# A change to a kernel

A Trainium2 kernel in raw Bass. Each change is traced through the code before it is run; then its result is given, and at the end why.

## The inputs

The reference program's inputs, by name, type and shape:

~~~text
x: float32 [8, 256, 1024]
ctx_4096: float32 [8, 256, 1024]
pos_BxS2: int32 [8, 256]
mask_BxSxS2_ik0: int32 [8, 256, 256]
L0_xattn_Wq: float32 [1024, 4096]
L0_xattn_Wk: float32 [1024, 1024]
L0_xattn_Wv: float32 [1024, 1024]
L0_xattn_Wo: float32 [4096, 1024]
L0_ffn_qweight: int32 [128, 1024]
L0_ffn_qzeros: int32 [8, 128]
L0_ffn_scales: float32 [8, 1024]
L0_ffn_bias: float32 [1024]
~~~

## The kernel

This version passes the check below. Parts that the changes do not touch are left out, as marked.

~~~python
from contextlib import ExitStack
import numpy as np
import concourse.bass as bass
from concourse import mybir
ALU = mybir.AluOpType
ACT = mybir.ActivationFunctionType
F32 = mybir.dt.float32
F32R = mybir.dt.float32r
I32 = mybir.dt.int32
U8 = mybir.dt.uint8
AX = mybir.AxisListType
P = 128
E = 1024
KT = E // P
B, S = 8, 256
H, KVH, D = 32, 8, 128
HD2 = D // 2
HALVES = 2
HB = B // HALVES
HT = HB * S
TT = HT // P
CT = 512
NW = 512
PAIRS = H // 2
# ... lines 25 to 35 left out
M1, M7, M4, M5, M3, M2, M6 = range(7)
# ... lines 37 to 40 left out
D_M1, D_M2, D_M6, D_M7, D_M4, D_M5, D_M3 = range(7)
D_RIGHT = (4, 5, 1, 2, 3, 0, 6)
KS = KT // 2
# ... lines 44 to 52 left out
def build(nc, x, ctx_t, x_tiles, x_pieces, pos, mask, wq, wk, wv, wo, qweight, qzeros, scales, bias, table, ident, out):
# ... lines 54 to 56 left out
    with ExitStack() as stack:
        def sem(name):
            return stack.enter_context(nc.semaphore(name))
        def dram(name, shape):
            return nc.dram_tensor(name, shape, F32, kind="Internal").ap()
        def sb(name, shape, dt):
            return stack.enter_context(nc.sbuf_tensor(name, shape, dt))
        identity = sb("identity", [P, P], F32)
        xring = [sb(f"xring{i}", [P, E], F32) for i in range(2)]
        wraw = [sb(f"wraw{i}", [P, E], F32) for i in range(2)]
# ... lines 67 to 70 left out
        ln_tmp = sb("ln_tmp", [P, 4, 2 * TT], F32)
# ... lines 72 to 75 left out
        ps = stack.enter_context(nc.psum_tensor("ps", [P, 8, NW], F32))
        with ExitStack() as early:
            def sb_ab(name, shape, dt):
                return early.enter_context(nc.sbuf_tensor(name, shape, dt))
# ... lines 80 to 92 left out
        with ExitStack() as late:
            def sb_c(name, shape, dt):
                return late.enter_context(nc.sbuf_tensor(name, shape, dt))
            a_parts = sb_c("a_parts", [P, 2, 2, E], F32R)
            b_parts = sb_c("b_parts", [P, 2, 2, NW], F32R)
            left_c = sb_c("left_c", [P, KS, E], F32)
            rows = sb_c("rows", [P, 16, E], F32)
            turned = sb_c("turned", [P, 8 * E], F32)
            left_b = sb_c("left_b", [P, KS, E], F32)
            left_m = sb_c("left_m", [P, 2, E], F32)
            bias_rows = sb_c("bias_rows", [P, E], F32)
            spare = sb_c("spare", [P, 8, NW], F32)
            xn = sb_c("xn", [P, 4, E], F32)
# ... lines 106 to 136 left out
        rope_half = [rope_tmp, s_buf[:, 0:2 * NW].rearrange("p (a n) -> p a n", a=2)]
# ... lines 138 to 142 left out
        w_raw = [b[:, :].rearrange("p (k d) -> p k d", k=KT) for b in wraw]
        mask_i = o_buf[:, :, :, :, :].bitcast(I32).rearrange("p a b c k -> p a b c k")
        packed, scale_rows = turned[:, 0:E].bitcast(I32), turned[:, E:2 * E]
        zeros_f = turned[:, 2 * E:3 * E].bitcast(I32)
        w_pair = turned[:, 3 * E:5 * E].rearrange("p (h c) -> p h c", h=2)
        w_sums = turned[:, 5 * E:7 * E].rearrange("p (o c) -> p o c", o=4)
# ... lines 149 to 155 stand in the diff
        x_in = [sem(f"x_in{i}") for i in range(4)]
        raw_in = [sem(f"raw_in{i}") for i in range(2)]
        table_in, rope_in = sem("table_in"), [sem(f"rope_in{c}") for c in range(2)]
# ... lines 159 to 189 left out
        left_hi, left_lo = sem("left_hi"), sem("left_lo")
        right_sum, right_hi, right_lo = sem("right_sum"), sem("right_hi"), sem("right_lo")
        step_done, m_done, m_out = sem("step_done"), sem("m_done"), sem("m_out")
        m_spared, m_added = sem("m_spared"), sem("m_added")
        side_in, main_in = [sem(f"side_in{k}") for k in range(KS)], [sem(f"main_in{k}") for k in range(KS)]
        w_made, w_summed, w_stored = sem("w_made"), sem("w_summed"), sem("w_stored")
        y_act, y_turned = sem("y_act"), sem("y_turned")
# ... lines 197 to 203 stand in the diff
        held = sem("held")
        first_in = [sem(f"first_in{i}") for i in range(2)]
        pool_first = sem("pool_first")
        KH = KT // 2
        block = stack.enter_context(nc.Block())
        def products(eng, dst, left, right, ks, first, last):
            for k in ks:
                lh, ll = left(k)
                rh, rl = right(k)
                eng.matmul(dst, lh, rh, start=(k == first), stop=False)
                eng.matmul(dst, lh, rl, start=False, stop=False)
                mm = eng.matmul(dst, ll, rh, start=False, stop=(k == last))
            return mm
        def hold(eng):
            eng.sem_inc(held, 1)
# ... lines 219 to 224 left out
        def row_tile(r):
            tset, half, bb, qt = r // 8, r // 4 % 2, r // 2 % 2, r % 2
# ... lines 227 to 229 left out
        EVEN, ODD = 0, 8
        M_TO = {M1: ((ODD, 1, ALU.add),),
# ... lines 232 to 236 left out
                M6: ((ODD, 1, ALU.add),)}
# ... lines 238 to 245 left out
        STEPS = 7 * PAIRS
        DENSE_AT = (25, 27, 35, 37, 43, 45, 54, 56)
        SUMS_AT = (28, 38, 46, 57)
# ... lines 249 to 257 stand in the diff
            n = (s - STEPS) // KS + 1
# ... lines 259 to 271 stand in the diff
        def turned_block(tset, kt):
            return y_dram[tset, 4 * kt:4 * kt + 4].rearrange("q i a n -> (q i) (a n)")
        @block.sync
        def _(sp):
# ... lines 276 to 287 left out
            def load_head(i, src):
                if i >= 2:
                    sp.wait_ge(w_lo, i - 1)
                sp.dma_start(w_raw[i % 2], src).then_inc(raw_in[i % 2], 16)
            def load_rows(t):
                if t >= 2:
                    sp.wait_ge(ln_chain, 2 * t - 2)
                sp.dma_start(xring[t % 2][:, :], x_rows[t]).then_inc(x_in[t % 2], 16)
# ... lines 296 to 428 left out
            def attention(G, half, first=False, last=False, switch=False):
                g, nh = (0, 1) if switch else (G - half * 8 + 1, half)
                for u8 in range(UPG):
# ... lines 432 to 441 left out
                    if 0 <= j < 2 and not last:
                        src = wq[(2 * (p + 2) + j) % H] if switch else wq[G * 4 + (2 * par + 4 + j - 32 * half)]
# ... lines 444 to 489 left out
            def load_right(s):
# ... lines 491 to 506 left out
                elif m == M5:
                    sp.dma_start(raw[:, 0:NW], wo[p, 1, :, NW:E]).then_inc(right_in[s % 2], 16)
                else:
                    sp.dma_start(raw[:, 0:NW], wo[p, 0, :, 0:NW]).then_inc(right_in[s % 2], 16)
# ... lines 511 to 517 left out
            for s in range(4, STEPS):
# ... lines 519 to 525 left out
                if s < 20:
                    r = (s - 4 + 8) % 16
                    sp.dma_start(rows[:, r, :], x_rows[row_tile(r)]).then_inc(rows_in[r // 8], 16)
# ... lines 529 to 540 left out
                if s - 5 in SUMS_AT:
# ... lines 542 to 544 left out
                    sp.dma_start(w_dram[k, :, 4, :], w_pair[:, 0, 0:NW]).then_inc(w_stored, 16)
                    sp.dma_start(w_dram[k, :, 5:7, :], w_pair[:, 1, :].rearrange("p (o c) -> p o c", o=2)
                                 ).then_inc(w_stored, 16)
                if 93 <= s < 101:
                    sp.wait_ge(y_turned, 8)
                    j, a0 = (s - 93) // 2, (s - 93) % 2 * 2
                    for a in (a0, a0 + 1):
                        store_turned(sp, 0, 2 * j, 2 * j + 2, a, turned_stored[j])
                if s in (97, 99, 101, 103):
# ... lines 554 to 615 stand in the diff
            pe.wait_ge(pool_first, 1)
            for i in range(10):
                pe.matmul(ps[:, BK_T, 0:P], rope_tmp[:, 0, 0:P], rope_tmp[:, 0, 0:P], start=True, stop=True)
            def kv_bank(k):
# ... lines 620 to 624 left out
                return ps[:, BK_KV[k % 4], :]
# ... lines 626 to 638 left out
            def key_unit(k, head):
# ... lines 640 to 642 left out
                products(pe, kv_bank(k), lambda i: [wq_t[:, head % 2, i, l, :] for l in range(2)],
                         lambda i: [act_v[:, l, i, c * CT:(c + 1) * CT] for l in range(2)],
                         range(KT), 0, KT - 1).then_inc(kv_done, 1)
# ... lines 646 to 760 left out
            for m, (j, c) in enumerate(TILES):
# ... lines 762 to 770 left out
                products(pe, ps[:, BK_Q + m % 2, :], lambda k: [wq_t[:, j, k, l, :] for l in range(2)],
                         lambda k: [act_v[:, l, k, c * CT:(c + 1) * CT] for l in range(2)],
                         range(KT), 0, KT - 1).then_inc(q_done, 1)
# ... lines 774 to 780 left out
            def block_step(m, p, s, slot):
                pe.wait_ge(left_lo, s + 1)
                pe.wait_ge(right_lo, s + 1)
# ... lines 784 to 786 left out
                for i in range(8):
                    if begins:
                        if m > 0:
                            pe.wait_ge(m_out, 8 * (m - 1) + i + 1)
# ... lines 791 to 796 left out
                    lh, ll = [a_parts[:, slot, l, i * P:(i + 1) * P] for l in range(2)]
                    rh, rl = [b_parts[:, slot, l, :] for l in range(2)]
                    dst = ps[:, i, :]
                    pe.matmul(dst, lh, rh, start=(begins and not onto), stop=False, skip_group_check=True)
                    pe.matmul(dst, lh, rl, start=False, stop=False, skip_group_check=True)
                    mm = pe.matmul(dst, ll, rh, start=False, stop=ends, skip_group_check=True)
                    if i == 7:
                        mm.then_inc(step_done, 1)
                    elif ends:
                        mm.then_inc(m_done, 1)
            for m in range(7):
                block_step(m, 0, m * PAIRS, 0)
                with pe.Fori(0, 7) as h:
                    block_step(m, None, h * 2 + (m * PAIRS + 1), 1)
# ... lines 811 to 835 stand in the diff
            for s in range(STEPS, END):
                dense_step(s)
        @block.scalar
        def _(act):
            def ring_hi(item):
                act.wait_ge(c_in[item % 2], (item // 2 + 1) * 16)
                if C_WV1 <= item < C_H1 or item >= C_WV0:
                    a = item - (C_WV1 if item < C_H1 else C_WV0)
                    act.wait_ge(kv_done, V_H0_N0 + TT if item < C_H1 else V_H1_N1 + TT)
                    act.activation(wv_parts[:, 2 * a:2 * a + 2, 0, :], cring_wv[item % 2], ACT.Copy).then_inc(c_hi, 1)
# ... lines 846 to 849 left out
                act.activation(act_v[:, 0, :, t * P:(t + 1) * P], cring[item % 2], ACT.Copy).then_inc(c_hi, 1)
            def head_hi(i, count, freed=None):
# ... lines 852 to 854 left out
                act.activation(wq_t[:, i % 2, :, 0, :], w_raw[i % 2], ACT.Copy).then_inc(w_hi, 1)
            def value_hi(k):
# ... lines 857 to 859 left out
                act.activation(kv_out[k % 4][:, 0, :], ps[:, BK_KV[k % 4], :], ACT.Copy).then_inc(kv_hi, 1)
            def store_unit(k):
                act.wait_ge(kv_lo, k + 1)
                src = kv_out[k % 4].bitcast(F32)
                if is_value(k):
                    t = k % TT
                    n = 1 if V_H0_N1 <= k < K_H1 else 0
                    b, kt = (HB if k >= V_H1_N1 else 0) + t // 2, t % 2
                    dst = v_dram[b, :, kt, :, n * NW:(n + 1) * NW]
                else:
                    half, u = (0, k - K_H0) if k < V_H0_N1 else (1, k - K_H1)
                    dst = k_dram[u // 2, half * 2 + u % 2]
                act.dma_start(dst, src).then_inc(kv_stored[k % 4], 16)
            def key_hi(k, count):
                act.wait_ge(k_sum, count)
                act.wait_ge(kv_stored[k % 4], stores_before(k))
                act.activation(kv_out[k % 4][:, 0, :], rope_half[k % 2][:, 0, :], ACT.Copy, scale=SCALE).then_inc(kv_hi, 1)
# ... lines 877 to 954 left out
            def exponents(G, u8):
                par = u8 % 2
                for j in range(2):
                    act.wait_ge(max_done, G * 16 + (2 * u8 + j + 1))
                    for qt in range(2):
                        e = act.activation(probs[:, par, j, qt, :], score_v[:, par, j, qt * S:(qt + 1) * S], ACT.Exp,
                                           bias=neg_max[:, par, j, qt:qt + 1], scale=-1.0,
# ... lines 962 to 1050 left out
            def product_copied(m, n):
# ... lines 1052 to 1057 left out
                for i in range(8):
                    if i < 7:
                        act.wait_ge(m_done, 7 * m + i + 1)
                    else:
                        act.wait_ge(step_done, (m + 1) * PAIRS)
                    act.activation(spare[:, i, :], ps[:, i, :], ACT.Copy).then_inc(m_spared, 1)
            def root(value, first, n):
# ... lines 1065 to 1072 stand in the diff
                if s % PAIRS == 0:
                    two, n = spared(s // PAIRS - 1)
                    if two:
                        product_copied(s // PAIRS - 1, n)
                if s == 88:
                    root(2, 0, 8)
                if s in EVEN_AT:
                    for r in range(8):
                        if EVEN_AT[r] == s:
                            if r >= 4:
# ... lines 1083 to 1128 stand in the diff
            def ring_lo(item):
                dve.wait_ge(c_hi, item + 2)
                if C_WV1 <= item < C_H1 or item >= C_WV0:
                    a = item - (C_WV1 if item < C_H1 else C_WV0)
                    dst, hi, src = (wv_parts[:, 2 * a:2 * a + 2, 1, :], wv_parts[:, 2 * a:2 * a + 2, 0, :],
                                    cring_wv[item % 2])
                else:
                    t = item % TT if item < TT else item - C_H1
                    dst, hi, src = (act_v[:, 1, :, t * P:(t + 1) * P], act_v[:, 0, :, t * P:(t + 1) * P],
                                    cring[item % 2])
                dve.tensor_tensor(dst, src, hi.bitcast(F32), ALU.subtract).then_inc(c_lo, 1)
            def head_lo(i):
                dve.wait_ge(w_hi, i + 1)
                dve.tensor_tensor(wq_t[:, i % 2, :, 1, :], w_raw[i % 2], wq_t[:, i % 2, :, 0, :].bitcast(F32),
                                  ALU.subtract).then_inc(w_lo, 1)
            def value_lo(k):
                dve.wait_ge(kv_hi, k + 1)
                dve.tensor_tensor(kv_out[k % 4][:, 1, :], ps[:, BK_KV[k % 4], :], kv_out[k % 4][:, 0, :].bitcast(F32),
                                  ALU.subtract).then_inc(kv_lo, 1)
# ... lines 1148 to 1163 left out
            def key_lo(k):
                dve.wait_ge(kv_hi, k + 1)
                dve.scalar_tensor_tensor(kv_out[k % 4][:, 1, :], rope_half[k % 2][:, 0, :], SCALE,
                                         kv_out[k % 4][:, 0, :].bitcast(F32), ALU.mult, ALU.subtract).then_inc(kv_lo, 1)
# ... lines 1168 to 1172 left out
            def inverse_std(which, first, n):
                tiles = slice(first, first + n)
                dve.wait_ge(ln_chain, chain[0])
                for t in range(first, first + n):
                    dve.bn_aggr(mean_var[:, t, :], stats[:, t, :, :]).then_inc(ln_chain, 1)
                chain[0] += n
                dve.wait_ge(ln_chain, chain[0])
                dve.tensor_scalar(ln_tmp[:, 0, tiles], mean_var[:, tiles, 1], EPS, None, ALU.add).then_inc(ln_var, 1)
                dve.wait_ge(ln_root, which + 1)
                y, w, v = ln_tmp[:, 2, tiles], ln_tmp[:, 3, tiles], ln_tmp[:, 0, tiles]
                dve.reciprocal(y, ln_tmp[:, 1, tiles]).then_inc(ln_chain, 1)
                dve.wait_ge(ln_chain, chain[0] + 1)
                dve.tensor_tensor(w, y, y, ALU.mult).then_inc(ln_chain, 1)
                dve.wait_ge(ln_chain, chain[0] + 2)
                dve.tensor_tensor(w, w, v, ALU.mult).then_inc(ln_chain, 1)
                dve.wait_ge(ln_chain, chain[0] + 3)
                dve.tensor_scalar(w, w, -0.5, 1.5, ALU.mult, ALU.add).then_inc(ln_chain, 1)
                dve.wait_ge(ln_chain, chain[0] + 4)
                dve.tensor_tensor(inv_std[:, tiles], y, w, ALU.mult).then_inc(ln_ready, 1)
                chain[0] += 4
                dve.wait_ge(ln_ready, which + 1)
# ... lines 1194 to 1325 left out
            def tail_low(u8):
                for kt in range(2):
                    dve.wait_ge(tail_hi, 2 * (u8 - 4) + kt + 1)
                    bank = (BK_Q if u8 < 7 else BK_S[1]) + kt
                    hi, lo = [probs_t[u8 % 2][:, l, :, kt, :] for l in range(2)]
# ... lines 1331 to 1393 left out
            attention(7, 0, switch=True)
            attention(8, 1, fresh_masks=True)
            with dve.Fori(9, 15) as G:
# ... lines 1397 to 1405 stand in the diff
                        dve.wait_ge(m_done, 7 * m + i + 1)
                    else:
                        dve.wait_ge(step_done, (m + 1) * PAIRS)
                    base, n, op = M_TO[m][0]
                    dst = rows[:, base + i, n * NW:(n + 1) * NW]
                    if op == ALU.add:
                        dve.tensor_tensor(dst, ps[:, i, :], dst, ALU.add).then_inc(m_out, 1)
                    else:
                        dve.tensor_tensor(dst, dst, ps[:, i, :], ALU.subtract).then_inc(m_out, 1)
            def product_again(m, i):
                base, n, op = M_TO[m][1]
                dst = rows[:, base + i, n * NW:(n + 1) * NW]
                dve.tensor_tensor(dst, dst, spare[:, i, :], op).then_inc(m_added, 1)
            def dense_full(i):
# ... lines 1420 to 1425 left out
                dve.tensor_tensor(w, w.bitcast(I32), zeros_f, ALU.subtract).then_inc(dq_step, 1)
                dve.wait_ge(dq_step, 2 * i + 2)
                dve.tensor_tensor(w, w, scale_rows, ALU.mult).then_inc(w_made, 1)
            def mean_scaled(first, n):
                tiles = slice(first, first + n)
                dve.tensor_tensor(ln_tmp[:, 0, tiles], mean_var[:, tiles, 0], inv_std[:, tiles], ALU.mult).then_inc(ln_chain, 1)
                chain[0] += 1
# ... lines 1433 to 1439 stand in the diff
            def row_stats(r):
                tile_stats(r, rows[:, r, :])
# ... lines 1442 to 1447 stand in the diff
                    if m == M1:
                        dve.wait_ge(rows_in[1], 8 * 16)
                    if m == M7:
                        dve.wait_ge(rows_in[0], 8 * 16)
                    product_out(m)
# ... lines 1453 to 1470 left out
                if s == 88:
                    inverse_std(1, 0, 8)
                    mean_scaled(0, 8)
                    dve.wait_ge(w_stored, 12 * 16)
                for r in range(8):
                    if EVEN_AT[r] == s:
                        dve.wait_ge(y_act, r + 1)
                        turn_row(xn[:, r % 4, :], r)
                if s in (93, 94):
# ... lines 1480 to 1559 stand in the diff
                for t in range(TT):
                    i = half * TT + t
                    pool.indirect_dma_start(gathered[:, t, :], None, table,
                                            bass.IndirectOffsetOnAxis(ap=idx[:, i:i + 1], axis=0)).then_inc(table_in, 16)
            def rope_sum(tmp, wait, value, done):
                pool.wait_ge(wait, value)
                pool.tensor_tensor(tmp[:, 0, :], tmp[:, 0, :], tmp[:, 1, :], ALU.add).then_inc(done, 1)
# ... lines 1567 to 1578 left out
            def centre_piece(i):
# ... lines 1580 to 1582 left out
                pool.tensor_tensor(x_pair[i % 4], x_pair[i % 4], mean, ALU.subtract).then_inc(x_centred, 1)
            def centre_tile(t):
                pool.wait_ge(x_in[t % 4], (10 if t % 4 < 2 else 2) * 16 + (t // 4 + 1) * 16)
                mean = moments[0][:, 0, t * P:(t + 1) * P].rearrange("p (a t) -> p a t", a=1).broadcast_to([P, KT, P])
                pool.tensor_tensor(x_tile[t % 4], x_tile[t % 4], mean, ALU.subtract).then_inc(x_centred, 1)
            pool.memset(rope_tmp[:, 0, 0:P], 0.0).then_inc(pool_first, 1)
            pool.wait_ge(c_hi, 2)
            pool.tensor_tensor(act_v[:, 1, KH:KT, 0:P], cring[0][:, KH:KT, :], act_v[:, 0, KH:KT, 0:P].bitcast(F32),
                               ALU.subtract).then_inc(pool_first, 1)
# ... lines 1592 to 1607 left out
            def query_lo(tile, m):
                j, c = tile
                pool.wait_ge(q_hi, m + 1)
                pool.tensor_tensor(q_parts[:, c, j, 1, :], rope_tmp[:, 0, :], q_parts[:, c, j, 0, :].bitcast(F32),
                                   ALU.subtract).then_inc(q_lo, 1)
            def turned_lo(G, u8):
                pool.wait_ge(pt_hi, G * UPG + (u8 + 1))
                hi, lo = [probs_t[u8 % 2][:, l, :, :, :].rearrange("p a k n -> p (a k n)") for l in range(2)]
                pool.tensor_tensor(lo, pt_raw[:, u8 % 2, :], hi.bitcast(F32), ALU.subtract).then_inc(pt_lo, 1)
            def combine(q, slot, part, fresh=False):
                a11, a12, a21, a22 = [o_buf[:, slot, a, j, :] for a in range(2) for j in range(2)]
                if part == 0:
# ... lines 1620 to 1622 left out
                    pool.tensor_tensor(s_sums[:, L_M1, :], a11, a22, ALU.add)
                    pool.tensor_tensor(s_sums[:, L_M7, :], a12, a22, ALU.subtract)
                else:
                    pool.tensor_tensor(s_sums[:, L_M5, :], a11, a12, ALU.add)
                    pool.tensor_tensor(s_sums[:, L_M2, :], a21, a22, ALU.add)
# ... lines 1628 to 1636 stand in the diff
                    return
                pool.wait_ge(right_in[s % 2], rights_in(s))
                one, two = wraw[s % 2][:, 0:NW], wraw[s % 2][:, NW:E]
                if m == M4:
                    one, two = two, one
                pool.tensor_tensor(wraw[s % 2][:, 0:NW], one, two, RIGHT_SUMS[m]).then_inc(right_sum, 1)
# ... lines 1643 to 1670 left out
            def weight_sum(k, j):
# ... lines 1672 to 1678 left out
                pool.tensor_tensor(w_sums[:, j, :], one, two, ALU.subtract).then_inc(w_summed, 1)
            def add_bias(r):
                if r == 0:
                    pool.wait_ge(bias_in, 16)
                pool.tensor_tensor(rows[:, r, :], rows[:, r, :], bias_rows[:, :], ALU.add).then_inc(biased, 1)
            right_summed(2)
            for s in range(2, STEPS):
                step_lo(s)
                if s + 1 < STEPS:
# ... lines 1688 to 1691 left out
                for j in range(4):
                    if s - j in SUMS_AT:
                        weight_sum(SUMS_AT.index(s - j), j)
                if s in BIAS_AT:
# ... lines 1696 to 1728 stand in the diff
    x = np.asarray(inputs["x"])
    tiles = x.reshape(HALVES * TT, P, KT, P)[:TT].transpose(0, 3, 2, 1)
    pieces = x.reshape(HALVES, 2, CT, KT // 2, 2, P)[1].transpose(0, 2, 4, 3, 1).reshape(KT, P, 2, CT)
    laid = {**inputs, "x_tiles": tiles, "x_pieces": pieces}
    a = {name: np.asarray(laid[name]) for name in _INS}
    a["ctx_4096"] = a["ctx_4096"].reshape(HALVES * TT, P, KT, P).transpose(0, 3, 2, 1)
    a["pos_BxS2"] = a["pos_BxS2"].reshape(HALVES * TT, P).T
    a["L0_xattn_Wq"] = a["L0_xattn_Wq"].reshape(KT, P, H, D).transpose(2, 1, 0, 3)
    a["L0_xattn_Wk"] = a["L0_xattn_Wk"].reshape(KT, P, KVH, D).transpose(2, 1, 0, 3)
    a["L0_xattn_Wv"] = a["L0_xattn_Wv"].reshape(KT // 2, 2, P, 2, NW).transpose(3, 0, 2, 1, 4)
# ... lines 1739 to 1753 left out
~~~

## The check

Each version is built for the chip and then run in the instruction-level simulator with its race detector on. The run must end, and the outputs must be finite and agree with the reference within bounds. A version can fail by a data race, a semaphore race, a deadlock, NaN or inf, wrong values, a read of memory that it has not written, or a refusal by the build. The simulator fills memory that was never written with NaN and refuses most reads of bytes that still belong to an earlier tile.

## Change 1, to the kernel above

~~~diff
--- before.py
+++ after.py
@@ -149,7 +149,9 @@
         zero_words = turned[:, 7 * E:7 * E + E // NIB].bitcast(I32)
         turned_v = turned[:, :].rearrange("p (k b r i) -> p r k b i", k=KT, b=4, r=8)
         turned_s = turned[:, :].rearrange("p (q n) -> p q n", q=4 * KT)
-        main = [left_m[:, 0, :], left_m[:, 1, :], xring[0][:, :], xring[1][:, :]]
+        a_flat = a_parts[:, :, :, :].rearrange("p s l c -> p (s l c)")
+        second = [left_m[:, k // 2, k % 2 * NW:(k % 2 + 1) * NW] for k in range(KT // 2)]
+        third = [xring[k // 2][:, k % 2 * NW:(k % 2 + 1) * NW] for k in range(KT // 2)]
         ident_in, pos_in, mask_in = sem("ident_in"), sem("pos_in"), sem("mask_in")
         c_in = [sem(f"c_in{i}") for i in range(2)]
         wv_in = [sem(f"wv_in{i}") for i in range(4)]
@@ -197,7 +199,7 @@
         turned_stored = [sem(f"turned_stored{k}") for k in range(KS)]
         ln_less = sem("ln_less")
         right_more = [sem(f"right_more{i}") for i in range(2)]
-        s1_made, left_summed, c_less = sem("s1_made"), sem("left_summed"), sem("c_less")
+        left_half, left_summed = sem("left_half"), sem("left_summed")
         d_copied, d_out, u_added, biased, biased_v = (sem("d_copied"), sem("d_out"), sem("u_added"), sem("biased"),
                                                       sem("biased_v"))
         z_step, dq_step = sem("z_step"), sem("dq_step")
@@ -249,9 +251,30 @@
         STATS_AT = (82, 83, 84, 85, 86, 86, 87, 87)
         EVEN_AT = (89, 89, 90, 90, 91, 91, 92, 92)
         BIAS_AT = (90, 91, 92, 93, 94, 95)
-        END = STEPS + 7 * KS
+        SET = 7 * KS
+        END = STEPS + 2 * SET
         def dense_part(s):
-            return (s - STEPS) // KS, (s - STEPS) % KS
+            return (s - STEPS) // SET, (s - STEPS) % SET // KS, (s - STEPS) % KS
+        def dense_step_of(g, d, k):
+            return STEPS + g * SET + d * KS + k
+        def out_count(g, d, i):
+            return 24 * g + 4 * (d - 1) + i + 1
+        def sum_count(g, d, k):
+            return 16 * g + {D_M6: 0, D_M7: 4, D_M5: 8, D_M3: 12}[d] + k + 1
+        def added_count(g, d, i):
+            return 12 * g + {D_M7: 0, D_M4: 4, D_M5: 8}[d] + i + 1
+        def part_a(s):
+            j = s % 3
+            return a_flat[:, j * E:(j + 1) * E].rearrange("p (l c) -> p l c", l=2)
+        def part_b(s):
+            j = s % 3
+            return b_parts[:, j, :, :] if j < 2 else a_flat[:, 3 * E:4 * E].rearrange("p (l c) -> p l c", l=2)
+        def bank_of(d, i):
+            return i + (4 if d in (D_M6, D_M5, D_M3) else 0)
+        def y_half(block, k, low):
+            return block[:, k, :].rearrange("p (a r i) -> p a r i", a=4, r=8)[:, :, (0 if low == 0 else 4):(4 if low == 0 else 8), :]
+        def sum_view(x):
+            return x.rearrange("p (a r i) -> p a r i", a=4, r=4)
         def right_slot(s):
             return wraw[s % 2][:, s // 2 % 2 * NW:(s // 2 % 2 + 1) * NW]
         def right_loaded(s):
@@ -259,13 +282,15 @@
             return (right_in[s % 2], rights_in(STEPS - 2 + s % 2) + n * 16) if s % KS < 2 else (right_more[s % 2], n * 16)
         def dense_left(d, k):
             if d == D_M1:
-                return left_c[:, k, :]
-            return left_b[:, k, :] if d == D_M5 else main[k]
-        def bank_ready(eng, d, i):
-            if i < 7:
-                eng.wait_ge(m_done, 7 * (7 + d) + i + 1)
+                return y_half(left_c, k, 0)
+            if d in (D_M2, D_M4):
+                return y_half(left_b, k, 0 if d == D_M2 else 1)
+            return sum_view(second[k] if d in (D_M6, D_M3) else third[k])
+        def bank_ready(eng, g, d, i):
+            if i < 3:
+                eng.wait_ge(m_done, 49 + 3 * (7 * g + d) + i + 1)
             else:
-                eng.wait_ge(step_done, STEPS + (d + 1) * KS)
+                eng.wait_ge(step_done, dense_step_of(g, d, KS - 1) + 1)
         def store_turned(eng, tset, k0, k1, a, done):
             eng.dma_start(y_dram[tset, 4 * k0:4 * k1, :, a, :].rearrange("q i n -> i q n"),
                           turned_s[32 * a:32 * a + 32, 4 * k0:4 * k1]).then_inc(done, 16)
@@ -554,62 +579,52 @@
                     k = (s - 97) // 2
                     sp.wait_ge(turned_stored[k], 4 * 16)
                     sp.dma_start(left_c[:, k, :], turned_block(0, 2 * k)).then_inc(side_in[k], 16)
+                if 104 <= s < 108:
+                    k = s - 104
+                    sp.dma_start(left_b[:, k, :], turned_block(0, 2 * k + 1)).then_inc(main_in[k], 16)
             def dense_right(s):
-                d, k = dense_part(s)
+                _, d, k = dense_part(s)
                 sp.wait_ge(right_lo, s - 1 if s < STEPS + 2 else s - 3)
                 sp.dma_start(right_slot(s), w_dram[k, :, D_RIGHT[d], :]).then_inc(right_loaded(s)[0], 16)
-            def dense_main(s, tset, kt, free):
-                sp.wait_ge(left_lo, free)
-                sp.dma_start(main[s % KS], turned_block(tset, kt)).then_inc(main_in[s % KS], 16)
-            def dense_left_in(s):
-                d, k = dense_part(s)
-                if d == D_M2:
-                    dense_main(s, 0, 2 * k + 1, s - 3)
-                elif d == D_M6:
-                    sp.wait_ge(turned_stored[k], 8 * 16)
-                    dense_main(s, 1, 2 * k, s - 3)
-                    sp.dma_start(left_b[:, k, :], turned_block(1, 2 * k + 1)).then_inc(side_in[k], 16)
-                elif d == D_M7:
-                    dense_main(s, 1, 2 * k, s - 3)
-                elif d == D_M4:
-                    dense_main(s, 1, 2 * k + 1, s - 3)
-                elif d == D_M3:
-                    dense_main(s, 0, 2 * k + 1, s - 7)
             def store_half(r, n):
                 sp.dma_start(o_rows[row_tile(r)][:, n * NW:(n + 1) * NW], rows[:, r, n * NW:(n + 1) * NW]
                              ).then_inc(out_stored, 16)
             sp.wait_ge(w_stored, 12 * 16)
             for s in (STEPS, STEPS + 2, STEPS + 1):
                 dense_right(s)
+            def store_out(g, d, i):
+                sp.wait_ge(d_out, out_count(g, d, i))
+                store_half(8 * g + i + (4 if d in (D_M4, D_M5) else 0), 1 if d in (D_M5, D_M3) else 0)
             for s in range(STEPS, END):
-                d, k = dense_part(s)
-                if s + 2 < END:
-                    dense_left_in(s + 2)
+                g, d, k = dense_part(s)
+                x = s - STEPS
                 if s + 3 < END:
                     dense_right(s + 3)
-                if s == STEPS + KS + 1:
-                    sp.wait_ge(y_turned, 16)
-                    for j in range(2):
-                        for a in range(2):
-                            store_turned(sp, 1, 2 * j, 2 * j + 2, a, turned_stored[j])
-                elif s in (STEPS + KS + 2, STEPS + KS + 3):
-                    j = s - STEPS - KS
-                    for a in range(4):
+                if 15 <= x < 23:
+                    if x == 15:
+                        sp.wait_ge(y_turned, 16)
+                    j, a0 = (x - 15) // 2, (x - 15) % 2 * 2
+                    for a in (a0, a0 + 1):
                         store_turned(sp, 1, 2 * j, 2 * j + 2, a, turned_stored[j])
-                if d == D_M4:
-                    for i in (2 * k, 2 * k + 1):
-                        sp.wait_ge(d_out, i + 1)
-                        store_half(i, 0)
-                if d == D_M3:
-                    for i in (2 * k, 2 * k + 1):
-                        sp.wait_ge(d_out, 24 + i + 1)
-                        store_half(8 + i, 0)
-            for i in range(8):
-                sp.wait_ge(d_out, 32 + i + 1)
-                store_half(8 + i, 1)
-            for i in range(8):
-                sp.wait_ge(d_out, 40 + i + 1)
-                store_half(i, 1)
+                if 22 <= x < 26:
+                    sp.wait_ge(turned_stored[x - 22], 8 * 16)
+                    sp.wait_ge(left_summed, sum_count(0, D_M5, x - 22))
+                    sp.dma_start(left_c[:, x - 22, :], turned_block(1, 2 * (x - 22))).then_inc(side_in[x - 22], 16)
+                if 26 <= x < 30:
+                    sp.wait_ge(left_summed, sum_count(0, D_M3, x - 26))
+                    sp.dma_start(left_b[:, x - 26, :], turned_block(1, 2 * (x - 26) + 1)).then_inc(main_in[x - 26], 16)
+                if k >= 2:
+                    for i in (2 * k - 4, 2 * k - 3):
+                        if d == D_M6:
+                            store_out(g, D_M2, i)
+                        elif d == D_M5:
+                            store_out(g, D_M4, i)
+                        elif d == D_M3:
+                            store_out(g, D_M5, i)
+                        elif d == D_M1 and g == 1:
+                            store_out(0, D_M3, i)
+            for i in range(4):
+                store_out(1, D_M3, i)
             sp.wait_ge(out_stored, 32 * 16)
         @block.tensor
         def _(pe):
@@ -811,25 +826,29 @@
                     block_step(m, None, h * 2 + (m * PAIRS + 2), 0)
                 block_step(m, PAIRS - 1, m * PAIRS + PAIRS - 1, 1)
             def dense_step(s):
-                d, k = dense_part(s)
+                g, d, k = dense_part(s)
                 pe.wait_ge(left_lo, s + 1)
                 pe.wait_ge(right_lo, s + 1)
                 onto = d in (D_M2, D_M4, D_M3)
-                for i in range(8):
+                for i in range(4):
                     if k == 0:
-                        if d == D_M1:
-                            pe.wait_ge(m_out, 48 + i + 1)
-                        elif d == D_M2:
-                            pe.wait_ge(d_copied, i + 1)
+                        if d == D_M2:
+                            pe.wait_ge(d_copied, 4 * g + i + 1)
+                        elif g == 0 and d in (D_M1, D_M6):
+                            pe.wait_ge(m_out, 48 + bank_of(d, i) + 1)
+                        elif d == D_M1:
+                            pe.wait_ge(d_out, out_count(0, D_M4, i))
+                        elif d == D_M6:
+                            pe.wait_ge(d_out, out_count(0, D_M3, i))
                         else:
-                            pe.wait_ge(d_out, 8 * (d - 2) + i + 1)
-                    lh, ll = [a_parts[:, s % 2, l, i * P:(i + 1) * P] for l in range(2)]
-                    rh, rl = [b_parts[:, s % 2, l, :] for l in range(2)]
-                    dst = ps[:, i, :]
+                            pe.wait_ge(d_out, out_count(g, {D_M7: D_M2, D_M4: D_M7, D_M5: D_M6, D_M3: D_M5}[d], i))
+                    lh, ll = [part_a(s)[:, l, i * P:(i + 1) * P] for l in range(2)]
+                    rh, rl = [part_b(s)[:, l, :] for l in range(2)]
+                    dst = ps[:, bank_of(d, i), :]
                     pe.matmul(dst, lh, rh, start=(k == 0 and not onto), stop=False, skip_group_check=True)
                     pe.matmul(dst, lh, rl, start=False, stop=False, skip_group_check=True)
                     mm = pe.matmul(dst, ll, rh, start=False, stop=(k == KS - 1), skip_group_check=True)
-                    if i == 7:
+                    if i == 3:
                         mm.then_inc(step_done, 1)
                     elif k == KS - 1:
                         mm.then_inc(m_done, 1)
@@ -1065,8 +1084,11 @@
                 act.wait_ge(ln_var, value)
                 act.activation(ln_tmp[:, 1, first:first + n], ln_tmp[:, 0, first:first + n], ACT.Sqrt).then_inc(ln_root, 1)
             def row_scaled(dst, r):
-                act.wait_ge(ln_less, max(r // 4, 1))
-                act.activation(dst, rows[:, r, :], ACT.Identity, bias=ln_tmp[:, 3, r:r + 1],
+                src = rows[:, r, :]
+                if r >= 8:
+                    dst, src = dst.rearrange("p (k c) -> p k c", k=KT), src.rearrange("p (c k) -> p k c", k=KT)
+                act.wait_ge(ln_less, r // 8 + 1)
+                act.activation(dst, src, ACT.Identity, bias=ln_tmp[:, 3, r:r + 1],
                                scale=inv_std[:, r:r + 1]).then_inc(y_act, 1)
             for s in range(2, STEPS):
                 step_hi(s)
@@ -1083,46 +1105,32 @@
                                 act.wait_ge(y_turned, r - 3)
                             row_scaled(xn[:, r % 4, :], r)
             def dense_hi(s):
-                d, k = dense_part(s)
-                act.wait_ge(step_done, s - 1)
+                g, d, k = dense_part(s)
+                act.wait_ge(step_done, (STEPS - 1, STEPS, STEPS)[s - STEPS] if s < STEPS + 3 else s - 2)
                 act.wait_ge(*right_loaded(s))
-                act.activation(b_parts[:, s % 2, 0, :], right_slot(s), ACT.Copy).then_inc(right_hi, 1)
+                act.activation(part_b(s)[:, 0, :], right_slot(s), ACT.Copy).then_inc(right_hi, 1)
                 if d == D_M1:
-                    act.wait_ge(side_in[k], 16)
+                    act.wait_ge(side_in[k], 16 * g + 16)
                 elif d in (D_M2, D_M4):
-                    act.wait_ge(main_in[k], (1 if d == D_M2 else 4) * 16)
-                elif d == D_M5:
-                    act.wait_ge(s1_made, k + 1)
+                    act.wait_ge(main_in[k], 16 * g + 16)
                 else:
-                    act.wait_ge(left_summed, (0, 0, 0, KS, 0, 0, 2 * KS)[d] + k + 1)
-                act.activation(a_parts[:, s % 2, 0, :].rearrange("p (r a i) -> p a r i", r=8, a=4),
-                               dense_left(d, k).rearrange("p (a r i) -> p a r i", r=8, a=4), ACT.Copy).then_inc(left_hi, 1)
+                    act.wait_ge(left_summed, sum_count(g, d, k))
+                act.activation(part_a(s)[:, 0, :].rearrange("p (r a i) -> p a r i", r=4, a=4), dense_left(d, k), ACT.Copy
+                               ).then_inc(left_hi, 1)
             for s in range(STEPS, END):
+                g, d, k = dense_part(s)
                 dense_hi(s)
-                if s == STEPS + 1:
-                    root(3, 8, 4)
-                    act.wait_ge(y_turned, 8)
-                if s == STEPS + 2:
-                    for r in range(8, 11):
-                        row_scaled(xn[:, r % 4, :], r)
-                    root(4, 12, 4)
-                if s == STEPS + 3:
-                    row_scaled(xn[:, 3, :], 11)
-                    for r in range(12, 14):
-                        row_scaled(left_b[:, r % 4, :], r)
-                if s == STEPS + 4:
-                    for r in range(14, 16):
-                        row_scaled(left_b[:, r % 4, :], r)
-                if s == STEPS + KS + 1:
-                    act.wait_ge(y_turned, 16)
-                    for j in range(2):
-                        for a in range(2, 4):
-                            store_turned(act, 1, 2 * j, 2 * j + 2, a, turned_stored[j])
-                if s == STEPS + KS:
+                if d == D_M2 and k == 1:
                     act.wait_ge(m_added, 32)
-                    for i in range(8):
-                        bank_ready(act, D_M1, i)
-                        act.activation(spare[:, i, :], ps[:, i, :], ACT.Copy).then_inc(d_copied, 1)
+                    for i in range(4):
+                        bank_ready(act, g, D_M1, i)
+                        act.activation(spare[:, 4 * g + i, :], ps[:, bank_of(D_M1, i), :], ACT.Copy).then_inc(d_copied, 1)
+                if s == STEPS + 5:
+                    root(3, 8, 8)
+                if STEPS + 6 <= s < STEPS + 14:
+                    r = 8 + s - STEPS - 6
+                    act.wait_ge(y_turned, 8 if r < 12 else r - 3)
+                    row_scaled(xn[:, r % 4, :], r)
         @block.vector
         def _(dve):
             chain = [0]
@@ -1397,9 +1405,9 @@
                 attention(G, 1)
             attention(15, 1, last=True)
             out_copy(15, UPG - 1)
-            def product_out(m):
+            def product_out(m, banks=range(8)):
                 two, before = spared(m)
-                for i in range(8):
+                for i in banks:
                     if two:
                         dve.wait_ge(m_spared, 8 * before + i + 1)
                     elif i < 7:
@@ -1433,7 +1441,8 @@
                 dve.wait_ge(ln_chain, chain[0])
                 dve.tensor_scalar(ln_tmp[:, 3, tiles], ln_tmp[:, 0, tiles], -1.0, None, ALU.mult).then_inc(ln_less, 1)
             def turn_row(src, r):
-                dve.transpose(turned_v[:, r % 8], src.rearrange("p (b i k) -> p k b i", b=4, k=KT)).then_inc(y_turned, 1)
+                src = src.rearrange("p (b i k) -> p k b i", b=4, k=KT) if r < 8 else src.rearrange("p (k b i) -> p k b i", k=KT, b=4)
+                dve.transpose(turned_v[:, r % 8], src).then_inc(y_turned, 1)
             def row_biased(r):
                 dve.wait_ge(bias_in, 16)
                 dve.tensor_tensor(rows[:, r, :], rows[:, r, :], bias_rows[:, :], ALU.add).then_inc(biased_v, 1)
@@ -1442,6 +1451,45 @@
             def half_stats(r, n):
                 dve.bn_stats(stats[:, r, n, :], rows[:, r, n * NW:(n + 1) * NW]).then_inc(ln_chain, 1)
                 chain[0] += 1
+            def dense_sum(g, d, k):
+                if d == D_M6:
+                    dve.wait_ge(side_in[k], 16 * g + 16)
+                    dve.wait_ge(main_in[k], 16 * g + 16)
+                    if g > 0:
+                        dve.wait_ge(left_lo, dense_step_of(g - 1, D_M3, k) + 1)
+                    dve.tensor_tensor(sum_view(second[k]), y_half(left_c, k, 1), y_half(left_b, k, 1), ALU.add
+                                      ).then_inc(left_half, 1)
+                    dve.wait_ge(left_half, 4 * g + k + 1)
+                    dve.tensor_tensor(sum_view(second[k]), sum_view(second[k]), y_half(left_c, k, 0), ALU.subtract
+                                      ).then_inc(left_summed, 1)
+                elif d == D_M7:
+                    dve.wait_ge(left_lo, dense_step_of(g - 1, D_M5, k) + 1 if g > 0 else STEPS)
+                    dve.tensor_tensor(sum_view(third[k]), y_half(left_c, k, 0), y_half(left_c, k, 1), ALU.subtract
+                                      ).then_inc(left_summed, 1)
+                elif d == D_M5:
+                    dve.wait_ge(left_lo, dense_step_of(g, D_M7, k) + 1)
+                    dve.tensor_tensor(sum_view(third[k]), y_half(left_c, k, 1), y_half(left_b, k, 1), ALU.add
+                                      ).then_inc(left_summed, 1)
+                elif d == D_M3:
+                    dve.wait_ge(left_lo, dense_step_of(g, D_M6, k) + 1)
+                    dve.tensor_tensor(sum_view(second[k]), y_half(left_b, k, 0), sum_view(second[k]), ALU.subtract
+                                      ).then_inc(left_summed, 1)
+            def dense_out(g, d):
+                for i in range(4):
+                    bank_ready(dve, g, d, i)
+                    low, high = rows[:, 8 * g + i, :], rows[:, 8 * g + 4 + i, :]
+                    if d == D_M6:
+                        dve.wait_ge(d_copied, 4 * g + i + 1)
+                        dst = spare[:, 4 * g + i, :]
+                    elif d == D_M2:
+                        dve.wait_ge(biased, 6 * g + i + 1)
+                        dst = low[:, 0:NW]
+                    else:
+                        if d == D_M5:
+                            dve.wait_ge(d_out, out_count(g, D_M7, i))
+                        dve.wait_ge(u_added, added_count(g, {D_M7: D_M7, D_M4: D_M4, D_M5: D_M7, D_M3: D_M5}[d], i))
+                        dst = low[:, NW:E] if d == D_M3 else high[:, 0:NW] if d == D_M4 else high[:, NW:E]
+                    dve.tensor_tensor(dst, ps[:, bank_of(d, i), :], dst, ALU.add).then_inc(d_out, 1)
             for s in range(2, STEPS):
                 if s % PAIRS == 1 and s > PAIRS:
                     m = s // PAIRS - 1
@@ -1480,80 +1528,38 @@
                     row_biased(s - 87)
                 if 102 <= s < 110:
                     half_stats(8 + s - 102, 0)
+                if s >= STEPS - KS:
+                    dense_sum(0, D_M6, s - STEPS + KS)
             def dense_lo(s):
-                d, k = dense_part(s)
+                g, d, k = dense_part(s)
                 dve.wait_ge(left_hi, s + 1)
-                hi, lo = [a_parts[:, s % 2, l, :].rearrange("p (r a i) -> p a r i", r=8, a=4) for l in range(2)]
-                dve.tensor_tensor(lo, dense_left(d, k).rearrange("p (a r i) -> p a r i", r=8, a=4), hi.bitcast(F32),
-                                  ALU.subtract).then_inc(left_lo, 1)
-            def dense_sum(s):
-                d, k = dense_part(s)
-                if d == D_M6:
-                    dve.wait_ge(s1_made, k + 1)
-                    dve.tensor_tensor(main[k], left_b[:, k, :], left_c[:, k, :], ALU.subtract).then_inc(left_summed, 1)
-                elif d == D_M7:
-                    dve.wait_ge(main_in[k], 3 * 16)
-                    dve.tensor_tensor(main[k], left_c[:, k, :], main[k], ALU.subtract).then_inc(left_summed, 1)
-                elif d == D_M5:
-                    dve.tensor_tensor(left_c[:, k, :], left_c[:, k, :], left_b[:, k, :], ALU.subtract).then_inc(c_less, 1)
-                elif d == D_M3:
-                    dve.wait_ge(c_less, k + 1)
-                    dve.wait_ge(main_in[k], 5 * 16)
-                    dve.tensor_tensor(main[k], main[k], left_c[:, k, :], ALU.add).then_inc(left_summed, 1)
-            def dense_out(d):
-                for i in range(8):
-                    bank_ready(dve, d, i)
-                    if d == D_M6:
-                        dve.wait_ge(d_copied, i + 1)
-                        dst = spare[:, i, :]
-                    elif d == D_M2:
-                        if i < 6:
-                            dve.wait_ge(biased, i + 1)
-                        else:
-                            dve.wait_ge(biased_v, i - 5)
-                        dst = rows[:, EVEN + i, 0:NW]
-                    elif d == D_M3:
-                        dve.wait_ge(u_added, 16 + i + 1)
-                        dst = rows[:, EVEN + i, NW:E]
-                    elif d == D_M4:
-                        dve.wait_ge(u_added, 8 + i + 1)
-                        dst = rows[:, ODD + i, 0:NW]
-                    else:
-                        dve.wait_ge(u_added, i + 1)
-                        dst = rows[:, ODD + i, NW:E]
-                    dve.tensor_tensor(dst, ps[:, i, :], dst, ALU.add).then_inc(d_out, 1)
+                hi, lo = [part_a(s)[:, l, :].rearrange("p (r a i) -> p a r i", r=4, a=4) for l in range(2)]
+                dve.tensor_tensor(lo, dense_left(d, k), hi.bitcast(F32), ALU.subtract).then_inc(left_lo, 1)
             for s in range(STEPS, END):
-                d, k = dense_part(s)
-                if k == 1:
-                    if d > D_M2:
-                        dense_out(d - 1)
+                g, d, k = dense_part(s)
+                x = s - STEPS
                 dense_lo(s)
-                if s + 1 < END:
-                    dense_sum(s + 1)
-                if s == STEPS:
-                    product_out(M6)
-                    for r in range(8, 12):
-                        dve.wait_ge(m_out, 48 + r - 8 + 1)
-                        half_stats(r, 1)
-                elif s == STEPS + 1:
-                    inverse_std(2, 8, 4)
-                    mean_scaled(8, 4)
-                elif s == STEPS + 2:
-                    for r in range(12, 16):
-                        dve.wait_ge(m_out, 48 + r - 8 + 1)
-                        half_stats(r, 1)
-                    inverse_std(3, 12, 4)
-                    mean_scaled(12, 4)
+                if s + 2 < END and s + 2 >= STEPS + 2 * KS + KS:
+                    dense_sum(*dense_part(s + 2))
+                if x < 2:
+                    product_out(M6, range(4 * x, 4 * x + 4))
+                for r in ((), (), (8, 9, 10), (11, 12, 13), (14, 15))[x] if x < 5 else ():
+                    dve.wait_ge(m_out, 48 + r - 8 + 1)
+                    half_stats(r, 1)
+                if x == 5:
+                    inverse_std(2, 8, 8)
+                    mean_scaled(8, 8)
                     for j in range(KS):
                         dve.wait_ge(turned_stored[j], 4 * 16)
-                if STEPS + 2 <= s < STEPS + 5:
-                    for r in ((8,), (9, 10, 11), (12, 13, 14, 15))[s - STEPS - 2]:
-                        dve.wait_ge(y_act, r + 1)
-                        turn_row(xn[:, r % 4, :] if r < 12 else left_b[:, r % 4, :], r)
-                elif s in (STEPS + 6, STEPS + 7):
-                    for r in (2 * (s - STEPS), 2 * (s - STEPS) + 1):
-                        row_biased(r)
-            dense_out(D_M3)
+                if 7 <= x < 15:
+                    r = 8 + x - 7
+                    dve.wait_ge(y_act, r + 1)
+                    turn_row(xn[:, r % 4, :], r)
+                if k == 1 and s >= STEPS + 2 * KS and d != D_M2:
+                    dense_out(g if d > D_M1 else g - 1, d - 1 if d > D_M1 else D_M3)
+                if 28 <= x < 32:
+                    row_biased(12 + x - 28)
+            dense_out(1, D_M3)
         @block.gpsimd
         def _(pool):
             def gather(half):
@@ -1628,9 +1634,8 @@
                     pool.tensor_tensor(s_sums[:, L_M6, :], a21, a11, ALU.subtract).then_inc(comb_done, 1)
             def step_lo(s):
                 pool.wait_ge(right_hi, s + 1)
-                src = wraw[s % 2][:, 0:NW] if s < STEPS else right_slot(s)
-                pool.tensor_tensor(b_parts[:, s % 2, 1, :], src, b_parts[:, s % 2, 0, :].bitcast(F32),
-                                  ALU.subtract).then_inc(right_lo, 1)
+                src, dst = (wraw[s % 2][:, 0:NW], b_parts[:, s % 2, :, :]) if s < STEPS else (right_slot(s), part_b(s))
+                pool.tensor_tensor(dst[:, 1, :], src, dst[:, 0, :].bitcast(F32), ALU.subtract).then_inc(right_lo, 1)
             def right_summed(s):
                 m = s // PAIRS
                 if m not in RIGHT_SUMS:
@@ -1696,33 +1701,24 @@
                     r = BIAS_AT.index(s)
                     pool.wait_ge(y_act, r + 1)
                     add_bias(r)
-            def first_sum(k):
-                pool.wait_ge(main_in[k], 2 * 16)
-                pool.wait_ge(side_in[k], 32)
-                pool.tensor_tensor(left_b[:, k, :], left_b[:, k, :], main[k], ALU.add).then_inc(s1_made, 1)
-            def add_second(i, dst):
-                pool.wait_ge(d_out, 8 + i + 1)
-                pool.tensor_tensor(dst, dst, spare[:, i, :], ALU.add).then_inc(u_added, 1)
+            def add_second(g, d, i):
+                dst = rows[:, 8 * g + i + (0 if d == D_M5 else 4), :]
+                pool.wait_ge(d_out, out_count(g, D_M6, i))
+                dst = dst[:, 0:NW] if d == D_M4 else dst[:, NW:E]
+                pool.tensor_tensor(dst, dst, spare[:, 4 * g + i, :], ALU.add).then_inc(u_added, 1)
             for s in range(STEPS, END):
-                d, k = dense_part(s)
+                g, d, k = dense_part(s)
+                x = s - STEPS
                 step_lo(s)
-                if STEPS + 2 <= s < STEPS + 6:
-                    pool.wait_ge(y_act, 8 + s - STEPS - 1)
-                    add_bias(8 + s - STEPS - 2)
-                elif STEPS + 6 <= s < STEPS + 10:
-                    first_sum(s - STEPS - 6)
-                elif d == D_M7:
-                    if k == 0:
-                        pool.wait_ge(biased, 10)
-                        pool.wait_ge(biased_v, 6)
-                    for i in (2 * k, 2 * k + 1):
-                        add_second(i, rows[:, ODD + i, NW:E])
-                elif d == D_M4:
-                    for i in (2 * k, 2 * k + 1):
-                        add_second(i, rows[:, ODD + i, 0:NW])
-                elif d == D_M5:
-                    for i in (2 * k, 2 * k + 1):
-                        add_second(i, rows[:, EVEN + i, NW:E])
+                if x in (7, 9, 28, 30):
+                    r = 8 + (7, 9, 28, 30).index(x)
+                    pool.wait_ge(y_act, r + 1)
+                    add_bias(r)
+                if d in (D_M7, D_M4, D_M5):
+                    if d == D_M7 and k == 0:
+                        pool.wait_ge(biased, 6 + 4 * g)
+                        pool.wait_ge(biased_v, 2 + 4 * g)
+                    add_second(g, d, k)
 _INS = ["x", "ctx_4096", "x_tiles", "x_pieces", "pos_BxS2", "mask_BxSxS2_ik0", "L0_xattn_Wq", "L0_xattn_Wk", "L0_xattn_Wv",
         "L0_xattn_Wo", "L0_ffn_qweight", "L0_ffn_qzeros", "L0_ffn_scales", "L0_ffn_bias"]
 def laid_out(inputs):
~~~

### Trace

1. The hunks, in order.
- `main` is replaced by `a_flat`, `second` (left_m) and `third` (xring).
- Semaphores `s1_made` and `c_less` go, and `left_half` comes.
- Helpers are redefined for two sets of 28 steps: `part_a`, `part_b`, `bank_of`, the count functions, `dense_left`, `bank_ready`.
- Sync: left_b loads at s=104..107, set-1 reloads and stores at new steps, output stores recounted.
- PE: `dense_step` uses 4 banks, with new bank waits.
- Scalar: `row_scaled` view, `dense_hi` waits, copies and row work moved.
- Vector: `product_out` by banks, `turn_row`, `dense_sum`, `dense_out`, new loop.
- Pool: `step_lo` destination, `add_second`, bias at x=7, 9, 28, 30.

2. Constants. STEPS = 7*16 = 112, KS = 4, SET = 28, END = 168. With x = s-112, the products of set 0 are D_M1 0..3, D_M2 4..7, D_M6 8..11, D_M7 12..15, D_M4 16..19, D_M5 20..23, D_M3 24..27.

3. Do the counts of `left_summed` match issue order? Vector issues `dense_sum(0, D_M6, k)` at s=108..111 (1..4), D_M7 at x=10..13 (5..8), D_M5 at x=18..21 (9..12), D_M3 at x=22..25 (13..16). For set 1, D_M6 is at x=34..37 (17..20). `sum_count` gives 0, 4, 8, 12 plus 16g, so all match. `left_half` gives 4g+k+1, also right.

4. Do the algebra and banks agree? D_M1 and D_M2 share banks 0..3, D_M7 and D_M4 share 0..3, D_M5 and D_M3 share 4..7, and the second of each pair has `start=False`. D_M1 is copied to spare, D_M6 is added to it, and `add_second` adds that to high right, high left and low right. The left sums are c_high+b_high-c_low, c_low-c_high, c_high+b_high and b_low minus the first sum, which fits the Winograd form. The bits stay set from the first matmul of each pair, because Vector and Scalar accesses do not change them (the Trainium skill, PSUM page). This closes.

5. Are `m_done` and `step_done` right? The block phase gives 7*7 = 49 of `m_done`; each dense product then gives 3 (i=0..2), so `49 + 3*(7g+d) + i + 1` is exact. For i=3, `dense_step_of(g,d,3)+1` equals the `step_done` value after that step. For D_M1 of set 0: `m_done` 50, 51, 52 and `step_done` 116.

6. Could the bank waits deadlock? At x=4 PE waits `d_copied` 1, which Scalar issues at x=5 after `dense_hi(117)`, needing `step_done` 115 only. At x=12 Pool waits for `d_out` 5, issued by Vector at x=13 after `dense_lo(125)`; that needs `dense_hi(125)`, i.e. `step_done` 123 and a right load gated by `right_lo` 122. Both are already met. At x=24 PE waits for D_M5's outputs, issued at x=25; `dense_hi(137)` waits `step_done` 135, step 134. No cycle appears.

7. The output order: `dense_out` runs at k=1 of x=9 (D_M2), 13, 17, 21, 25, and x=29 (D_M3). `out_count` gives 1.., 5.., 9.., 13.., 17.., 21... The set 1 values start at 25. These agree.

8. Ring geometry. a_parts holds 4*1024 = 4096 elements. `part_a` takes j*1024..(j+1)*1024 for j=0..2, and `part_b` with j=2 takes 3072..4095. Within the dense phase, step s and step s-3 share a slot, and `dense_hi(s)` waits `step_done >= s-2`, meaning step s-3 has finished. For s=115 the value is 113, step 112 done. That closes the steady state.

9. The transition needs its own check, as the block phase uses two slots. The last block steps are `block_step(6, ..., 110, 0)` and `block_step(m, PAIRS - 1, m * PAIRS + PAIRS - 1, 1)`, which is step 111 in slot 1. Step 110 reads a elements 0..2047 and b_parts[:, 0]; step 111 reads a elements 2048..4095 and b_parts[:, 1].
- s=112: 112 = 3*37+1, so j=1. `part_a` is 1024..2047 (step 110's), but `part_b` is b_parts[:, 1] (step 111's).
- s=113: j=2, part_a 2048..3071 and part_b 3072..4095, both step 111's.
- s=114: j=0, part_a 0..1023 and b_parts[:, 0], step 110's.

10. Does the wait cover these? `act.wait_ge(step_done, (STEPS - 1, STEPS, STEPS)[s - STEPS] ...)` gives 111, 112, 112. Each block step increments `step_done` once, at i == 7, so 111 means steps 0..110 are complete. For s=113 and s=114 it suffices. For s=112 it covers part_a but not part_b, whose last reader is step 111.

11. Does another wait order the write `act.activation(part_b(s)[:, 0, :], ...)` at s=112 behind step 111? The next one is `right_loaded(112)`. Its DMA, `dense_right(112)`, waits `right_lo` at s-1 = 111, the low part of step 110, and `w_stored` 48-fold work unrelated to step 111's matmuls. `side_in[0]` comes after the write. Scalar's earlier work at s=111 is `step_hi(111)`, which produces step 111's own high part and so cannot wait for its matmuls. The old code used slot s%2 = 0 for step 112, for which 111 was the right value.

12. A second reader is exposed too. Pool's `step_lo(111)` waits `right_hi` 112 and reads `dst[:, 0, :]` of b_parts[:, 1]. Scalar may rewrite these bytes once step 110 is complete and the right DMA has landed; neither implies `right_lo` 112. So Pool's read and PE's 24 matmuls of step 111 (rh = b_parts[:, 1, 0, :]) are both unordered with the Scalar write. Pool's own write for step 112, `part_b(112)[:, 1, :]`, waits only `right_hi` 113 and also overlaps PE's read of rl.

13. Remaining places. `second[k]` is written at s=108..111 with no `left_lo` wait; whether anything else uses left_m in the block phase is in lines left out. left_b at s=104 likewise. `row_scaled` at r>=8 permutes columns and `turn_row` reads them as (k b i), the same element order. xn reuse there waits `y_turned` 8 for r < 12 and r-3 after, which is sufficient. The bias counts are 6 + 4 on Pool and 2 + 4 on Vector, matching the waits 6+4g and 2+4g.

14. Weighing. Counts, algebra and the steady ring close. The entry to the three-slot ring does not: at s=112 Scalar writes b_parts[:, 1] guarded only by step 110's completion, while step 111 still reads it. No chain of semaphores orders the pair on any schedule, so the race detector should report it before wrong values would be compared.

Verdict before the run: it fails with a data race (chance of passing: 4 in 100).

### Result

The version failed with a data race.

~~~text
RaceCondition: Single-core race (core 0)
WRITE(b_parts) without proper synchronization with prior op READ(b_parts) which is PE instruction #9671, but this WRITE is only synchronized with PE instructions through #9652.
Prior Instruction I-6719 :  PE Matmult out=[dt.float32@ps_set+3072:[[4096, 128], [1, 512]]] in=[dt.float32r@b_parts_set+1024:[[2048, 128], [1, 512]], dt.float32r@a_parts_set+2816:[[4096, 128], [1, 128]]] start_tensor_calc=False stop_tensor_calc=False tile_size=(128, 128) tile_position=(0, 0) 
Current Instruction I-9714 : ACT Activation wait:S[right_in0]>=1040 out=[dt.float32r@b_parts_set+1024:[[2048, 128], [1, 512]]] in=[dt.float32@wraw0_set:[[1024, 128], [1, 512]], 0, 1, 0] func=ActivationFunctionType.Copy  update:S[right_hi]++1
~~~

## Trying a fix

Step 10 found it: PE #9652 ends step 110; #9671, 19 matmuls later, is step 111's bank 6 reading `b_parts[:, 1]` at +1024. The repair must align the three-slot ring with STEPS, so that the existing waits 111, 112, 112 fit; both `j = s % 3` lines need it.

~~~diff
--- before.py
+++ after.py
@@ -265,8 +265,8 @@
             return 12 * g + {D_M7: 0, D_M4: 4, D_M5: 8}[d] + i + 1
         def part_a(s):
-            j = s % 3
+            j = (s - STEPS) % 3
             return a_flat[:, j * E:(j + 1) * E].rearrange("p (l c) -> p l c", l=2)
         def part_b(s):
-            j = s % 3
+            j = (s - STEPS) % 3
             return b_parts[:, j, :, :] if j < 2 else a_flat[:, 3 * E:4 * E].rearrange("p (l c) -> p l c", l=2)
         def bank_of(d, i):
~~~

Step 112 then takes a elements 0..1023 and `b_parts[:, 0]`, both last read by step 110, which count 111 covers. Steps 113 and 114 touch step 111's bytes and wait for 112. Steps three apart still share a slot behind `s - 2`. No wait is added, so no new cycle arises. The remaining risk is a later fault hidden so far, for instance in the reuse of `left_m`, `left_b` or `xring`, whose earlier users are partly left out. Chance of passing: 83 in 100.

The patched version passed the check.

The run confirms the remapped ring in the simulator; the patched version was not run on a chip. The patch cures the fault: no wait is added and the three-slot overlap is kept. The try's "both `j = s % 3` lines need it" is false by the printed lines: `part_a(112)` was already 1024..2047, step 110's bytes, so only `part_b` was at fault. No run tested either line alone. The "must" in the same paragraph is too strong: a wait for `step_done` 112 at step 112 would also order the write behind step 111 (not run).

## Why change 1 failed

A write must be ordered after every earlier reader of the bytes it overwrites; code and message both show this missing for step 112's write to `b_parts[:, 1]`. Before the change `s % 2` gave step 112 slot 0, last read by step 110, so `step_done` at 111 was enough. The overview skill page calls unsynchronised access by independent engines a real hazard, so a chip could multiply by overwritten values (not run).

The trace in hindsight. The forecast was right, by the true cause; steps 9 to 11 decided it.

False words:
- Step 6, "needing `step_done` 115 only": `dense_hi(117)` also waits on `right_loaded(117)` and `main_in[1]` at 16, and the copies wait on `m_added` 32 and `bank_ready`. The "i.e." for `dense_hi(125)` is short in the same way: it also waits on `left_summed` 6, which Vector issues at x=11.
- Step 11, "`w_stored` 48-fold work": the wait is 12*16 = 192.
- Step 12, "PE's 24 matmuls of step 111 (rh = b_parts[:, 1, 0, :])": 16 read rh, and 8 read rl.

The Pool read in step 12 is a sound second exposure. The patched version lacks it, because PE's step 110 waits for `right_lo` 111, so `step_done` 111 covers Pool's read of slot 0; slot 1 is now rewritten at step 113, whose wait for `step_done` 112 covers Pool's read for step 111 in the same way. Step 13 left `left_m` and `left_b` to left-out lines; the patched version's pass settles them for the simulator.

To carry over. When a ring changes its slot count part-way through a kernel, map the first trips of the new ring onto the last trips of the old one, buffer by buffer, and check that each first write is ordered after every earlier reader and writer of those bytes.
